# Order and waits of the GpSimd set-up fills in the projection phase (ones columns of V, constants, ones rows of the key stacks)

A Trainium2 kernel in raw Bass, reviewed for correctness before it was run.

## The reference

~~~python
import numpy as np
import jax
import jax.numpy as jnp
def _softmax(x, axis=-1):
    return jax.nn.softmax(x, axis=axis)
def _gelu(x):
    return jax.nn.gelu(x, approximate=True)
def _silu(x):
    return jax.nn.silu(x)
def _sigmoid(x):
    return jax.nn.sigmoid(x)
def _layernorm(x, axis=-1, eps=1e-05):
    m = jnp.mean(x, axis=axis, keepdims=True)
    v = jnp.var(x, axis=axis, keepdims=True)
    return (x - m) / jnp.sqrt(v + eps)
def _scatter_add(tgt, idx, src, axis=0):
    return tgt.at[idx].add(src)
def _segment_sum(src, seg, n):
    return jax.ops.segment_sum(src, seg, n)
kernel_name = 'mk_seq_postln_d1_jaxref_r4_95c1f3'
def setup_inputs(seed: int=0):
    np.random.seed(seed)
    _w = jnp.asarray
    def _L0_attn_setup():
        import jax, jax.numpy as jnp
        import numpy as np
        HIDDEN = 256
        HEADS = 16
        HEAD = HIDDEN // HEADS
        def _ternary_weight(key, shape):
            g = jax.random.normal(key, shape, dtype=jnp.float32)
            return jnp.where(jnp.abs(g) < 0.6, 0.0, jnp.sign(g)).astype(jnp.float32)
        def _tlin(x, w, s, b):
            return jnp.einsum('bsh,oh->bso', x, w) * s + b
        key = jax.random.key(seed)
        ks = jax.random.split(key, 10)
        x = jax.random.normal(ks[0], (2, 512, HIDDEN), dtype=jnp.float32)
        d = {'x': x}
        names = ['q', 'k', 'v', 'o']
        for i, n in enumerate(names):
            d[f'w_{n}'] = _ternary_weight(ks[1 + i], (HIDDEN, HIDDEN))
            d[f's_{n}'] = jnp.float32(0.02)
            d[f'b_{n}'] = jax.random.normal(ks[5 + i], (HIDDEN,), dtype=jnp.float32) * 0.02
        return d
    _L0_attn_in = _L0_attn_setup()
    def _L0_ffn_setup():
        import jax, jax.numpy as jnp
        import numpy as np
        BLOCK = 16
        _GRID = jnp.array([0.0, 0.5, 1.0, 1.5, 2.0, 3.0, 4.0, 6.0], dtype=jnp.float32)
        _MID = jnp.array([0.25, 0.75, 1.25, 1.75, 2.5, 3.5, 5.0], dtype=jnp.float32)
        def fp4_quant_dequant(x):
            shape = x.shape
            xb = x.reshape(shape[:-1] + (shape[-1] // BLOCK, BLOCK))
            scale = jnp.max(jnp.abs(xb), axis=-1, keepdims=True) / 6.0
            scale = jnp.maximum(scale, jnp.float32(1e-12))
            xn = xb / scale
            idx = jnp.searchsorted(_MID, jnp.abs(xn))
            q = _GRID[idx] * jnp.sign(xn) * scale
            return q.reshape(shape)
        def fp4_linear(x, w):
            xq = fp4_quant_dequant(x)
            wq = fp4_quant_dequant(w)
            return jnp.einsum('bsk,nk->bsn', xq, wq)
        key = jax.random.key(seed)
        k1, k2, k3, k4 = jax.random.split(key, 4)
        H, I = (256, 704)
        x = jax.random.normal(k1, (4, 1024, H), dtype=jnp.float32)
        w_gate = jax.random.normal(k2, (I, H), dtype=jnp.float32) * 0.02
        w_up = jax.random.normal(k3, (I, H), dtype=jnp.float32) * 0.02
        w_down = jax.random.normal(k4, (H, I), dtype=jnp.float32) * 0.02
        return {'x': x, 'w_gate': w_gate, 'w_up': w_up, 'w_down': w_down}
    _L0_ffn_in = _L0_ffn_setup()
    _d = {'L0_attn_x': _L0_attn_in['x'], 'L0_attn_w_q': _L0_attn_in['w_q'], 'L0_attn_s_q': _L0_attn_in['s_q'], 'L0_attn_b_q': _L0_attn_in['b_q'], 'L0_attn_w_k': _L0_attn_in['w_k'], 'L0_attn_s_k': _L0_attn_in['s_k'], 'L0_attn_b_k': _L0_attn_in['b_k'], 'L0_attn_w_v': _L0_attn_in['w_v'], 'L0_attn_s_v': _L0_attn_in['s_v'], 'L0_attn_b_v': _L0_attn_in['b_v'], 'L0_attn_w_o': _L0_attn_in['w_o'], 'L0_attn_s_o': _L0_attn_in['s_o'], 'L0_attn_b_o': _L0_attn_in['b_o'], 'L0_ffn_w_gate': _L0_ffn_in['w_gate'], 'L0_ffn_w_up': _L0_ffn_in['w_up'], 'L0_ffn_w_down': _L0_ffn_in['w_down']}
    _x0 = _d['L0_attn_x']
    _d['L0_attn_x'] = jax.random.normal(jax.random.fold_in(jax.random.key(seed), 1), (8, 1024, 256), dtype=_x0.dtype)
    del _x0
    return _d
def reference(L0_attn_x, L0_attn_w_q, L0_attn_s_q, L0_attn_b_q, L0_attn_w_k, L0_attn_s_k, L0_attn_b_k, L0_attn_w_v, L0_attn_s_v, L0_attn_b_v, L0_attn_w_o, L0_attn_s_o, L0_attn_b_o, L0_ffn_w_gate, L0_ffn_w_up, L0_ffn_w_down):
    def _L0_attn_ref(x, w_q, s_q, b_q, w_k, s_k, b_k, w_v, s_v, b_v, w_o, s_o, b_o):
        import jax, jax.numpy as jnp
        import numpy as np
        HIDDEN = 256
        HEADS = 16
        HEAD = HIDDEN // HEADS
        def _ternary_weight(key, shape):
            g = jax.random.normal(key, shape, dtype=jnp.float32)
            return jnp.where(jnp.abs(g) < 0.6, 0.0, jnp.sign(g)).astype(jnp.float32)
        def _tlin(x, w, s, b):
            return jnp.einsum('bsh,oh->bso', x, w) * s + b
        B, S, H = x.shape
        def split_heads(t):
            return t.reshape(B, S, HEADS, HEAD).transpose(0, 2, 1, 3)
        q = split_heads(_tlin(x, w_q, s_q, b_q))
        k = split_heads(_tlin(x, w_k, s_k, b_k))
        v = split_heads(_tlin(x, w_v, s_v, b_v))
        scores = jnp.einsum('bhqd,bhkd->bhqk', q, k) / jnp.sqrt(jnp.float32(HEAD))
        attn = jax.nn.softmax(scores, axis=-1)
        ctx = jnp.einsum('bhqk,bhkd->bhqd', attn, v)
        ctx = ctx.transpose(0, 2, 1, 3).reshape(B, S, H)
        return _tlin(ctx, w_o, s_o, b_o)
    def _L0_ffn_ref(x, w_gate, w_up, w_down):
        import jax, jax.numpy as jnp
        import numpy as np
        BLOCK = 16
        _GRID = jnp.array([0.0, 0.5, 1.0, 1.5, 2.0, 3.0, 4.0, 6.0], dtype=jnp.float32)
        _MID = jnp.array([0.25, 0.75, 1.25, 1.75, 2.5, 3.5, 5.0], dtype=jnp.float32)
        def fp4_quant_dequant(x):
            shape = x.shape
            xb = x.reshape(shape[:-1] + (shape[-1] // BLOCK, BLOCK))
            scale = jnp.max(jnp.abs(xb), axis=-1, keepdims=True) / 6.0
            scale = jnp.maximum(scale, jnp.float32(1e-12))
            xn = xb / scale
            idx = jnp.searchsorted(_MID, jnp.abs(xn))
            q = _GRID[idx] * jnp.sign(xn) * scale
            return q.reshape(shape)
        def fp4_linear(x, w):
            xq = fp4_quant_dequant(x)
            wq = fp4_quant_dequant(w)
            return jnp.einsum('bsk,nk->bsn', xq, wq)
        gate = fp4_linear(x, w_gate)
        y = fp4_linear(x, w_up)
        h = jax.nn.silu(gate) * y
        return fp4_linear(h, w_down)
    x = L0_attn_x
    x = _layernorm(x + _L0_attn_ref(x, L0_attn_w_q, L0_attn_s_q, L0_attn_b_q, L0_attn_w_k, L0_attn_s_k, L0_attn_b_k, L0_attn_w_v, L0_attn_s_v, L0_attn_b_v, L0_attn_w_o, L0_attn_s_o, L0_attn_b_o), axis=-1)
    x = _layernorm(x + _L0_ffn_ref(x, L0_ffn_w_gate, L0_ffn_w_up, L0_ffn_w_down), axis=-1)
    return x
_drawn_inputs = setup_inputs
def setup_inputs(seed=0):
    import zlib
    import numpy as np
    out = dict(_drawn_inputs(seed))
    spreads = {}
    factors = {'L0_attn_w_q': 8.0,
     'L0_attn_b_q': 8.0,
     'L0_attn_w_k': 8.0,
     'L0_attn_b_k': 8.0,
     'L0_attn_w_v': 8.0,
     'L0_attn_b_v': 8.0,
     'L0_attn_w_o': 8.0,
     'L0_attn_b_o': 2.899}
    for name, (base, spread) in spreads.items():
        noise = np.random.default_rng([zlib.crc32(name.encode()), seed]).standard_normal(out[name].shape)
        drawn = base * np.exp(spread * noise) if base else spread * noise
        out[name] = jnp.asarray(drawn.astype(out[name].dtype))
    for name, factor in factors.items():
        out[name] = (out[name] * factor).astype(out[name].dtype)
    return out
~~~

## The kernel before

This version failed with a data race:

~~~text
RaceCondition: Serialization hazard (Pool instruction with Q7 core 2 writing SBUF partitions 32-47 then Pool instruction with Q7 core 0 writing SBUF partitions 32-47): the earlier instruction is Pool instruction #7 and engine Pool is only synchronized with Pool instructions through #5 when the current instruction issues; two Q7 cores both reading, or both writing, the same 16 SBUF partitions at the same time can corrupt data and hang the Pool engine (seen on trn2 hardware). Make the Pool engine wait for the earlier instruction's completion before it issues the current one.
Earlier instruction:
I-1454 :  PL TensorScalarAffineSelect out=[dt.float32@ident_set:[[128, 128], [1, 128]]] in=[R[Pool_val_1065353216_1455], dt.float32@ident_set:[[128, 128], [1, 128]]] base=0 pattern=[[-1, 128]] channel_multiplier=1 compare_op=AluOpType.not_equal fill_value=nan  update:S[ident_ready]++1
Current instruction:
I-1465 :  PL Memset out=[dt.float32@ks_set+196608:[[6144, 32], [1, 6144]]] mode=Const constant=1065353216  update:S[ones_ready]++1
~~~

Parts that the change does not touch are left out, as marked.

~~~python
import itertools
import math
from contextlib import ExitStack
from dataclasses import dataclass
from typing import Callable
import concourse.bass as bass
from concourse import mybir
F32 = mybir.dt.float32
F32R = mybir.dt.float32r
BF16 = mybir.dt.bfloat16
ALU = mybir.AluOpType
ACT = mybir.ActivationFunctionType
AX = mybir.AxisListType
P = 128
BANK = 512
NB, S, H = 8, 1024, 256
T = NB * S
NH, D = 16, 16
I = 704
BLK = 16
HC = H // P
GH = 4
NG = NH // GH
AV = 32
GP = GH // 2
HALF = P // 2
PARTS_Q = (0, 0, 1)
PARTS_K = (0, 1, 0)
SLOTS = len(PARTS_Q)
DV = D + 1
NTILES = T // P
KR = SLOTS * D
KM = KR + 2
SCORE_ORDER = (1, 3, 0, 2)
RING = 3
PR = 3
PAIRS = 3
LOADS = 16 * 4 * SLOTS
NGR = NB * NG
QH = S // BANK
SB = 16
MU = GH * (S // P)
AHEAD = 4
LEAD = 2 * AHEAD
ARRIVED = 64
EPS = 1e-5
STEP = 2.0 ** 22
BEND = (STEP / 6.0) ** 0.5
FLAT = STEP * 4.0 / 3.0
NUDGE = 1.0 - 2.0 ** -22
PRODUCTS = ((0, 0), (0, 1), (1, 0))
MIDS = ((0.25, 0.5), (0.75, 0.5), (1.25, 0.5), (1.75, 0.5), (2.5, 1.0), (3.5, 1.0), (5.0, 2.0))
# ... lines 53 to 121 left out
                at = half * HALF + KR + part
                sp.dma_start(qs[at:at + 1, i.slot(RING)].bitcast(F32).rearrange("a j (t q) -> a (j t) q", q=P),
                             self.mrow[rows, part].bitcast(F32)).then_inc(self.arrived, 16)
def build(nc, x, w_q, s_q, b_q, w_k, s_k, b_k, w_v, s_v, b_v, w_o, s_o, b_o, w_gate, w_up, w_down, out):
    x_tok = x.rearrange("b s h -> (b s) h")
    out_tok = out.rearrange("b s h -> (b s) h")
    qk_dram = nc.dram_tensor("qk_parts", [2, 2, NB, H, S], F32, kind="Internal").ap()
    ctx_dram = nc.dram_tensor("ctx_raw", [NG, P, T], F32, kind="Internal").ap()
    rden_dram = nc.dram_tensor("rden", [NH, T], F32, kind="Internal").ap()
    with ExitStack() as ctx:
        sb = lambda name, shape, dt=F32: ctx.enter_context(nc.sbuf_tensor(name, shape, dt))
        sem = lambda name: ctx.enter_context(nc.semaphore(name))
        local = lambda inner: lambda name, shape, dt=F32: inner.enter_context(nc.sbuf_tensor(name, shape, dt))
        ps = ctx.enter_context(nc.psum_tensor("ps", [P, 8, BANK], F32))
        ident = sb("ident", [P, P])
        wT = sb("wT", [P, 2, HC, H])
        s_all = sb("s_all", [P, 4])
        b_col = sb("b_col", [P, 2, HC])
        b_row = sb("b_row", [P, 2, H])
        amax_w = sb("amax_w", [P, 3, 8 * H // BLK])
        rcp_w = sb("rcp_w", [P, 3, 8 * H // BLK])
        numbers = sb("numbers", [P, 4])
        qs = sb("qs", [P, RING, GP, S], F32R)
        ks = sb("ks", [P, RING, GP, S], F32R)
        stack_in = [sem(f"stack_in{j}") for j in range(RING)]
        negmax = sb("negmax", [P, RING, MU])
        mrow = sb("mrow", [MU, 2, P], F32R)
        craw = sb("craw", [P, QH, BANK])
        sums = sb("sums", [GH * SB, QH, BANK // SB])
        maxima_out = MaximaOut(mrow, sem("mrow_psum"), sem("mrow_chain"), sem("mrow_in"))
        qk_stored = [sem(f"qk_stored{j}") for j in range(2)]
        craw_stored = [sem(f"craw_stored{j}") for j in range(QH)]
        rden_ready = sem("rden_ready")
        rden_stored = sem("rden_stored")
        c_in = [sem(f"c_in{j}") for j in range(PAIRS)]
        x_in = [sem(f"x3_in{j}") for j in range(PAIRS)]
        weights_in = [sem(f"weights_in{j}") for j in range(4)]
        qk_consts_in = sem("qk_consts_in")
        vo_consts_in = sem("vo_consts_in")
        ffn_w_in = [sem(f"ffn_w_in{j}") for j in range(3)]
        first_maxima = sem("first_maxima")
        qk_float = sem("qk_float")
        v_ready = sem("v_ready")
        wt_ready = sem("wt_ready")
        wt_split = sem("wt_split")
        scales_done = sem("scales_done")
        with ExitStack() as inner:
            sbi = local(inner)
            vals = sbi("vals", [P, NTILES, NH, DV])
            first = project(nc, sbi, sem, x_tok, (w_q, w_k, w_v, w_o), (s_q, s_k, s_v, s_o), (b_q, b_k, b_v, b_o),
                            (w_gate, w_up, w_down), amax_w, rcp_w, scales_done, qk_dram, vals, ps, ident, wT, s_all, b_col, b_row, numbers, weights_in, qk_consts_in,
                            vo_consts_in, qs, ks, stack_in, negmax, maxima_out, qk_stored, first_maxima, qk_float,
                            v_ready)
        cin = sb("cin", [P, PAIRS, 2, HC, 2 * P])
        xin = sb("xin3", [P, PAIRS, 2, H])
        wguT = sb("wguT", [P, 2, HC, 2 * I], F32R)
        wdT = sb("wdT", [P, (I + P - 1) // P, H])
        buffers = feed_buffers(sb)
        room = sb("room", [P, PR * GH * BANK])
        with ExitStack() as inner:
            second = attend(nc, local(inner), sem, room, qk_dram, vals, ctx_dram, rden_dram, ps, ident,
                            (w_gate, w_up, w_down), amax_w, rcp_w, scales_done, ffn_w_in, wguT, wdT, qs, ks, stack_in, negmax, maxima_out,
                            qk_stored, first_maxima, qk_float, v_ready, wt_ready, wt_split, craw, sums, craw_stored,
                            rden_ready, rden_stored, x_tok, cin, xin, c_in, x_in)
        third = feed(nc, sb, sem, room, buffers, x_tok, ctx_dram, rden_dram, out_tok, ps, ident, wT, s_all, b_row,
                     wguT, wdT, wt_ready, wt_split, numbers, sums, craw_stored, rden_ready, rden_stored, cin, xin,
                     c_in, x_in)
        with nc.Block() as block:
            @block.sync
            def _(sp):
                first.sync(sp)
                second.sync(sp)
                third.sync(sp)
            @block.gpsimd
            def _(pool):
                first.gpsimd(pool)
                second.gpsimd(pool)
                third.gpsimd(pool)
            @block.tensor
            def _(pe):
                first.tensor(pe)
                second.tensor(pe)
                third.tensor(pe)
            @block.scalar
            def _(act):
                first.scalar(act)
                second.scalar(act)
                third.scalar(act)
            @block.vector
            def _(dve):
                first.vector(dve)
                second.vector(dve)
                third.vector(dve)
def project(nc, sb, sem, x_tok, ws, ss, bs, ffn_ws, amax_w, rcp_w, scales_done, qk_dram, vals, ps, ident, wT, s_all, b_col, b_row, numbers, weights_in,
            qk_consts_in, vo_consts_in, qs, ks, stack_in, negmax, maxima_out, qk_stored, first_maxima, qk_float, v_ready):
    C = BANK
    NCH = T // C
    TJ = C // P
    MAX_FROM = S // C + 2
    MAX_PER = 4
    TURN = MAX_FROM + MU // MAX_PER
    LAST = NTILES - S // P
    MX, QK, VV = 2, 4, 6
    w_nat = (vals[:, LAST:].rearrange("p t h d -> p (t h d)")[:, 0:4 * HC * H]
             .rearrange("p (m c h) -> p m c h", m=4, c=HC))
    xh = qs[:, 2].rearrange("p j n -> p (j n)").rearrange("p (s c n) -> p s c n", s=2, c=HC)
    wqk = sb("wqk", [P, 2, 2, HC, H], F32R)
    xin = sb("xin", [P, 2, TJ, H])
    xT = sb("xT", [P, 2, HC, C])
    xl = sb("xl", [P, 2, HC, C], F32R)
    qf = sb("qf", [P, 2, C])
    parts = sb("parts", [P, 2, 4, 2, C], F32R)
    stage = sb("stage", [P, 8 * H])
    stage_in = sem("stage_in")
    halfmax = sb("halfmax", [P, 2, 2, MU])
    ident_zero = sem("ident_zero")
    ident_ready = sem("ident_ready")
    numbers_ready = sem("numbers_ready")
    v_ones = sem("v_ones")
    wT_psum = sem("wT_psum")
    wT_ready = sem("wT_ready")
    w_split = sem("w_split")
    x_in = [sem(f"x_in{j}") for j in range(2)]
    xT_psum = sem("xT_psum")
    xT_ready = sem("xT_ready")
    xh_ready = sem("xh_ready")
    x_split = sem("x_split")
    qk_psum = sem("qk_psum")
    qk_split = sem("qk_split")
    ones_ready = sem("ones_ready")
    v_psum = sem("v_psum")
    max_psum = sem("max_psum0")
    max_read = sem("max_read0")
    max_whole = sem("max_whole0")
    def units(i):
        if i.k < MAX_FROM:
            return []
        first = (i.k - MAX_FROM) * MAX_PER
        return range(first, min(first + MAX_PER, MU + LEAD))
    def unit_at(u):
        group, n = divmod(u, MU)
        return group, n // (2 * GP), (n // 2) % GP, n % 2
    def scale_job(i):
        return {MAX_FROM - 2: 0, MAX_FROM - 1: 1, NCH - 2: 2}.get(i.k)
    def staged(job):
        if job == 2:
            return stage[:, 0:HC * I]
        return stage[0:I // 8, :]
    def chunks():
        return (At(None, k, 2) for k in range(NCH))
    def load_chunk(eng, i):
        eng.dma_start(xin[:, i.slot(2)], x_tok[bass.ds(i.lin(C), C), :].rearrange("(j p) h -> p j h", p=P)
                      ).then_inc(x_in[i.slot(2)], 16)
    def sync(sp):
        def load_weights(m):
            sp.dma_start(w_nat[:, m], ws[m].rearrange("(c p) i -> p c i", p=P)).then_inc(weights_in[m], 16)
        load_weights(0)
        load_chunk(sp, At(None, 0, 2))
        load_weights(1)
        load_weights(2)
        load_chunk(sp, At(None, 1, 2))
        load_weights(3)
        def first_groups(i):
            group = {MAX_FROM - 2: 0, MAX_FROM: 1}.get(i.k)
            if group is not None:
                sp.wait_ge(ones_ready, 2)
                for n in range(S // C):
                    sp.wait_ge(qk_stored[n], 64)
                load_stacks(sp, At(None, group, RING), qk_dram, qs, ks, stack_in)
        def stage_weights(job):
            if job is None:
                return
            wait(sp, scales_done, 3 * job)
            src = (ffn_ws[2].rearrange("(c p) i -> p c i", p=P) if job == 2
                   else ffn_ws[job].rearrange("(j p) h -> p j h", p=I // 8))
            dst = staged(job).rearrange("p (c i) -> p c i", c=src.shape[1])
            sp.dma_start(dst, src).then_inc(stage_in, 16)
        for i in chunks():
            stage_weights(scale_job(i))
            if i.k == TURN:
                maxima_out.into_stack(sp, qs, At(None, 0, RING), first_maxima, 1)
            for m in range(4):
                sp.wait_ge(qk_split, i.lin(4, m + 1))
                half = qk_dram[m // 2].rearrange("t b (c p) n -> b c p t n", p=P)
                half = half[bass.ds(i.turn(2, 1), 1), m % 2, :, :, i.slot(2) * C:(i.slot(2) + 1) * C]
                sp.dma_start(half.rearrange("b p t n -> (b p) t n"),
                             parts[:, i.slot(2), m].bitcast(F32)).then_inc(qk_stored[i.slot(2)], 16)
            first_groups(i)
    def gpsimd(pool):
        nc.gpsimd.memset(ident[:, :], 0.0).then_inc(ident_zero, 1)
        pool.wait_ge(ident_zero, 1)
        nc.gpsimd.affine_select(out=ident[:, :], in_=ident[:, :], compare_op=ALU.not_equal, fill=1.0, base=0,
                                pattern=[[-1, P]], channel_multiplier=1).then_inc(ident_ready, 1)
        for m in range(2):
            pool.dma_start(s_all[:, m:m + 1], ss[m].partition_broadcast(P)).then_inc(qk_consts_in, 16)
            pool.dma_start(b_col[:, m], bs[m].rearrange("(c p) -> p c", p=P),
                           allow_slow_non_contiguous=True).then_inc(qk_consts_in, 16)
        for m in range(2, 4):
            pool.dma_start(s_all[:, m:m + 1], ss[m].partition_broadcast(P)).then_inc(vo_consts_in, 16)
            pool.dma_start(b_row[:, m - 2], bs[m].partition_broadcast(P)).then_inc(vo_consts_in, 16)
        for half in range(2):
            top = half * HALF
            nc.gpsimd.memset(ks[top + P // 4:top + HALF, :, :, :].bitcast(F32), 1.0).then_inc(ones_ready, 1)
        nc.gpsimd.memset(vals[:, 0:LAST, :, D:DV], 1.0).then_inc(v_ones, 1)
        for n, value in enumerate((EPS, -0.5, 1e-12, FLAT)):
            nc.gpsimd.memset(numbers[:, n:n + 1], value).then_inc(numbers_ready, 1)
        pool.wait_ge(wT_psum, 4)
        nc.gpsimd.memset(vals[:, LAST:, :, D:DV], 1.0).then_inc(v_ones, 1)
    def tensor(pe):
        def weights_by_input(m):
            pe.wait_ge(weights_in[m], 16)
            for c in range(HC):
                for o in range(HC):
                    last = nc.tensor.transpose(ps[:, 2 + m, c * H + o * P:c * H + (o + 1) * P],
                                               w_nat[:, m, o, c * P:(c + 1) * P], ident[:, :])
            last.then_inc(wT_psum, 1)
        def transpose_x(i):
            pe.wait_ge(x_in[i.slot(2)], i.turn(2, 16, 16))
            wait(pe, x_split, i.lin(1))
            for c in range(HC):
                for j in range(TJ):
                    last = nc.tensor.transpose(ps[:, c, j * P:(j + 1) * P],
                                               xin[:, i.slot(2), j, c * P:(c + 1) * P], ident[:, :])
            last.then_inc(xT_psum, 1)
        pe.wait_ge(ident_ready, 1)
        weights_by_input(0)
        transpose_x(At(None, 0, 2))
        for m in range(1, 4):
            weights_by_input(m)
        pe.wait_ge(wT_ready, 4)
        pe.wait_ge(w_split, 2)
        def max_unit(i, k):
            if k >= len(units(i)):
                return
            u = units(i)[k]
            group, t, pair, bank = unit_at(u)
            if u % MU == 0:
                pe.wait_ge(stack_in[group], LOADS)
            if group == 1:
                pe.wait_ge(first_maxima, 1)
            wait(pe, max_read, u)
            for half in range(2):
                rows = slice(half * HALF, half * HALF + KR)
                last = nc.tensor.matmul(ps[:, MX + half, :], qs[rows, group, pair, t * P:(t + 1) * P],
                                        ks[rows, group, pair, bank * BANK:(bank + 1) * BANK],
                                        start=True, stop=True)
            last.then_inc(max_psum, 1)
        def queries_and_keys(i, m):
            wait(pe, qk_float, i.lin(4, m - 1))
            wait(pe, qk_split, i.lin(4, m - 1))
            for n, (a, b) in enumerate(PRODUCTS):
                if m == 0:
                    pe.wait_ge(x_split if b else xh_ready, i.lin(1, 1))
                x_half = xl if b else xh
                for c in range(HC):
                    last = nc.tensor.matmul(ps[:, QK + m % 2, :], wqk[:, a, m // 2, c, (m % 2) * P:(m % 2 + 1) * P],
                                            x_half[:, i.slot(2), c, :], start=n == 0 and c == 0,
                                            stop=n == len(PRODUCTS) - 1 and c == HC - 1)
            last.then_inc(qk_psum, 1)
        def values(i, j):
            if j % 2 == 0:
                wait(pe, v_ready, i.lin(2, j // 2 - 1))
            for c in range(HC):
                last = nc.tensor.matmul(ps[:, VV + j // 2, (j % 2) * H:(j % 2 + 1) * H],
                                        xT[:, i.slot(2), c, j * P:(j + 1) * P], wT[:, 0, c, :],
                                        start=c == 0, stop=c == HC - 1)
            if j % 2 == 1:
                last.then_inc(v_psum, 1)
        for i in chunks():
            if i.plus(1).ok(NCH):
                transpose_x(i.plus(1))
            if i.k == TURN:
                pe.wait_ge(max_whole, 1)
                maxima_out.transpose(nc, ps[:, MX], negmax, ident, At(None, 0, RING))
            pe.wait_ge(xT_ready, i.lin(1, 1))
            queries_and_keys(i, 0)
            max_unit(i, 0)
            queries_and_keys(i, 1)
            queries_and_keys(i, 2)
            max_unit(i, 1)
            queries_and_keys(i, 3)
            values(i, 0)
            max_unit(i, 2)
            values(i, 1)
            values(i, 2)
            max_unit(i, 3)
            values(i, 3)
    def scalar(act):
        def copy_xT(i):
            act.wait_ge(xT_psum, i.lin(1, 1))
            if i.plus(2).ok(NCH):
                load_chunk(act, i.plus(2))
            wait(act, v_psum, i.lin(2, -2))
            nc.scalar.activation(xh[:, i.slot(2)], ps[:, 0:2, :], ACT.Copy).then_inc(xh_ready, 1)
            nc.scalar.activation(xT[:, i.slot(2)], ps[:, 0:2, :], ACT.Copy).then_inc(xT_ready, 1)
        def copy_weights(m):
            act.wait_ge(wT_psum, m + 1)
            dst = wqk[:, 0, m] if m < 2 else wT[:, m - 2]
            nc.scalar.activation(dst, ps[:, 2 + m, :].rearrange("p (c o) -> p c o", c=HC),
                                 ACT.Copy).then_inc(wT_ready, 1)
        copy_weights(0)
        copy_xT(At(None, 0, 2))
        for m in range(1, 4):
            copy_weights(m)
        act.wait_ge(qk_consts_in, 64)
        for i in chunks():
            if i.plus(1).ok(NCH):
                copy_xT(i.plus(1))
            wait(act, qk_stored[i.slot(2)], i.turn(2, 64))
            for m in range(4):
                act.wait_ge(qk_psum, i.lin(4, m + 1))
                wait(act, qk_split, i.lin(4, m - 1))
                nc.scalar.activation(qf[:, m % 2], ps[:, QK + m % 2, :], ACT.Identity,
                                     bias=b_col[:, m // 2, m % 2:m % 2 + 1],
                                     scale=s_all[:, m // 2:m // 2 + 1])
                nc.scalar.activation(parts[:, i.slot(2), m, 0], ps[:, QK + m % 2, :], ACT.Identity,
                                     bias=b_col[:, m // 2, m % 2:m % 2 + 1],
                                     scale=s_all[:, m // 2:m // 2 + 1]).then_inc(qk_float, 1)
    def vector(dve):
        def take_max(i, k):
            if k < len(units(i)):
                u = units(i)[k]
                group, t, pair, bank = unit_at(u)
                dve.wait_ge(max_psum, u + 1)
                both = halfmax[:, group, bank].rearrange("p (a n) -> p a n", a=2)
                nc.vector.tensor_reduce(both[:, :, pair * (S // P) + t:pair * (S // P) + t + 1], ps[:, MX:MX + 2, :],
                                        AX.X, ALU.max, negate=True).then_inc(max_read, 1)
        def whole_max(group, tiles, done):
            whole, first, second = (a.rearrange("p (h t) -> p h t", t=S // P)[:, :, 0:tiles]
                                    for a in (negmax[:, group], halfmax[:, group, 0], halfmax[:, group, 1]))
            dve.wait_ge(max_read, done)
            nc.vector.tensor_tensor(whole, first, second, ALU.min).then_inc(max_whole, 1)
        def split_x(i):
            dve.wait_ge(xh_ready, i.lin(1, 1))
            nc.vector.tensor_tensor(xl[:, i.slot(2)], ps[:, 0:2, :], xh[:, i.slot(2)].bitcast(F32),
                                    ALU.subtract).then_inc(x_split, 1)
        def split_weights(m):
            dve.wait_ge(wT_ready, m + 1)
            nc.vector.tensor_tensor(wqk[:, 1, m], ps[:, 2 + m, :].rearrange("p (c o) -> p c o", c=HC),
                                    wqk[:, 0, m].bitcast(F32), ALU.subtract).then_inc(w_split, 1)
        def split_qk(i, m):
            p = parts[:, i.slot(2), m]
            dve.wait_ge(qk_float, i.lin(4, m + 1))
            nc.vector.tensor_tensor(p[:, 1], qf[:, m % 2], p[:, 0].bitcast(F32),
                                    ALU.subtract).then_inc(qk_split, 1)
        def weight_scales(job):
            if job is None:
                return
            w = staged(job).rearrange("p (n e) -> p n e", e=BLK)
            np_, nb = w.shape[0], w.shape[1]
            dve.wait_ge(stage_in, 16 * (job + 1))
            nc.vector.tensor_reduce(amax_w[0:np_, job, 0:nb], w, AX.X, ALU.max,
                                    apply_absolute_value=True).then_inc(scales_done, 1)
            dve.wait_ge(scales_done, 3 * job + 1)
            nc.vector.tensor_scalar(amax_w[0:np_, job, 0:nb], amax_w[0:np_, job, 0:nb], 1.0 / 6.0, 1e-12,
                                    ALU.mult, ALU.max).then_inc(scales_done, 1)
            dve.wait_ge(scales_done, 3 * job + 2)
            nc.vector.reciprocal(rcp_w[0:np_, job, 0:nb], amax_w[0:np_, job, 0:nb]).then_inc(scales_done, 1)
        def values(i, n):
            dve.wait_ge(v_psum, i.lin(2, n + 1))
            for j in (2 * n, 2 * n + 1):
                last = nc.vector.scalar_tensor_tensor(
                    out=vals[:, i.k * TJ + j, :, 0:D],
                    in0=ps[:, VV + n, (j % 2) * H:(j % 2 + 1) * H].rearrange("p (h d) -> p h d", d=D),
                    scalar=s_all[:, 2:3], in1=b_row[:, 0].rearrange("p (h d) -> p h d", d=D),
                    op0=ALU.mult, op1=ALU.add)
            last.then_inc(v_ready, 1)
        split_weights(0)
        split_x(At(None, 0, 2))
        split_weights(1)
        dve.wait_ge(vo_consts_in, 64)
        dve.wait_ge(wT_psum, 4)
        for i in chunks():
            if i.plus(1).ok(NCH):
                split_x(i.plus(1))
            if i.k == TURN:
                whole_max(0, S // P, MU)
                maxima_out.split(nc, dve, ps[:, MX], At(None, 0, RING), first_maxima)
            split_qk(i, 0)
            take_max(i, 0)
            split_qk(i, 1)
            split_qk(i, 2)
            take_max(i, 1)
            split_qk(i, 3)
            take_max(i, 2)
            values(i, 0)
            take_max(i, 3)
            values(i, 1)
            weight_scales(scale_job(i))
        whole_max(1, LEAD // GH, MU + LEAD)
    return Programs(sync, gpsimd, tensor, scalar, vector)
def ffn_weight_jobs(wgu, wd):
    np_ = wgu.shape[0]
    return [(wgu[:, 0].rearrange("p j (n e) -> p (j n) e", e=BLK), np_, 8 * H // BLK),
            (wgu[:, 1].rearrange("p j (n e) -> p (j n) e", e=BLK), np_, 8 * H // BLK),
            (wd[:, :, :].rearrange("p c (n e) -> p (c n) e", e=BLK), P, HC * I // BLK)]
def invert_sums(nc, dve, i, sums, craw_stored, rden_ready):
    for qh in range(QH):
        dve.wait_ge(craw_stored[qh], i.lin(32, 32))
    nc.vector.reciprocal(sums[:, :, :], sums[:, :, :]).then_inc(rden_ready, 1)
def store_rden(sp, i, rden_dram, sums, rden_ready, rden_stored):
    sp.wait_ge(rden_ready, i.lin(1, 1))
    n = i.lin(1)
    for qh in range(QH):
        dst = rden_dram[bass.ds((n % NG) * GH, GH), bass.ds((n // NG) * S + qh * BANK, BANK)]
        sp.dma_start(dst.rearrange("h (s n) -> h s n", s=SB), sums[:, qh]).then_inc(rden_stored, 16)
# ... lines 528 to 539 left out
def load_stacks(eng, i, qk_dram, qs, ks, stack_in):
    n = i.slot(RING)
    for side, stack, order in ((0, qs, PARTS_Q), (1, ks, PARTS_K)):
        groups = qk_dram[side].rearrange("t b (g j a d) n -> t (b g) a d j n", d=D, a=2, j=GP)
        for j, part in enumerate(order):
            for half in range(2):
                src = groups[part, bass.ds(i.lin(1), 1), half].rearrange("x d j n -> (x d) j n")
                at = half * HALF + j * D
                eng.dma_start(stack[at:at + D, n].bitcast(F32), src).then_inc(stack_in[n], 16)
def attend(nc, sb, sem, room, qk_dram, vals, ctx_dram, rden_dram, ps, ident, ffn_ws, amax_w, rcp_w,
           scales_done, ffn_w_in, wguT, wdT, qs, ks, stack_in, negmax, maxima_out, qk_stored, first_maxima, qk_float, v_ready, wt_ready, wt_split, craw, sums,
           craw_stored, rden_ready, rden_stored, x_tok, cin, xin, c_in, x_in):
    KT = S // P
    ST = QH * KT
    SRING = 3
    MX, SC, PV = 0, 4, 7
    IC = (I + P - 1) // P
    WB = I // 8
    FQ_STEPS = 6 * (2 * len(MIDS) + 5)
# ... lines 559 to 582 left out
    def items():
# ... lines 584 to 588 left out
        yield NGR - 1, None
    item = {which: n for n, which in enumerate(items())}
    def groups():
        return (At(None, k, RING) for k in range(-1, NGR))
# ... lines 593 to 630 left out
    def tensor(pe):
# ... lines 632 to 667 left out
        def values(i, s, half):
# ... lines 669 to 674 left out
            for h in range(GH):
                last = nc.tensor.matmul(ps[h * AV:h * AV + DV, PV, cols],
                                        vals[:, i.k // NG * KT + kt, i.k % NG * GH + h, :],
                                        prob[:, prob_slot(i, s), h, cols], start=kt == 0 and half == 0,
                                        stop=kt == KT - 1 and half == 1)
# ... lines 680 to 784 left out
    def gpsimd(pool):
# ... lines 786 to 794 left out
        for job, half in itertools.product(range(3), range(2)):
# ... lines 796 to 804 left out
            link(nc.gpsimd.tensor_tensor(norm, norm, norm, ALU.mult))
            for m, (mid, gain) in enumerate(MIDS):
                dst = mag if m == 0 else tmp
                link(nc.gpsimd.tensor_scalar(dst, norm, mid * mid, gain, ALU.is_gt, ALU.mult))
# ... lines 809 to 815 left out
def feed_buffers(sb):
    IC = (I + P - 1) // P
    NBX, NBH = H // BLK, I // BLK
# ... lines 819 to 836 left out
def feed(nc, sb, sem, room, buffers, x_tok, ctx_dram, rden_dram, out_tok, ps, ident, wT, s_all, b_row, wguT, wdT,
         wt_ready, wt_split, numbers, sums, craw_stored, rden_ready, rden_stored, cin, xin, c_in, x_in):
    NT = T // P
    IC = (I + P - 1) // P
    DN, WO, HT, GU, XT = 0, 1, 2, 4, 7
    U = 6
    NBX, NBH = H // BLK, I // BLK
# ... lines 844 to 891 left out
    def tensor(pe):
# ... lines 893 to 899 left out
        def gate_and_up(t):
            due(pe, "xqT_ready", t.lin(1, 1))
            due(pe, "h_made", t.lin(1))
            for n0 in range(0, 2 * I, BANK):
                n1 = min(n0 + BANK, 2 * I)
                for n, (a, b) in enumerate(PRODUCTS):
                    for c in range(HC):
                        last = nc.tensor.matmul(ps[:, GU + n0 // BANK, 0:n1 - n0], xqT[:, a, c, :],
# ... lines 908 to 943 left out
    def scalar(act):
# ... lines 945 to 976 left out
        def bend_x(t):
# ... lines 978 to 982 left out
            nc.scalar.activation(xm[:, :], bend_of_x[:, :], ACT.Identity,
                                 bias=numbers[:, 3:4]).then_inc(sems["xm_ready"], 1)
        def bend_h(t):
            n = t.slot(2)
# ... lines 987 to 991 left out
            nc.scalar.activation(hm[:, n], bend_of_h[:, :], ACT.Identity,
                                 bias=numbers[:, 3:4]).then_inc(sems["hm_ready"], 1)
        def copy_xqT(t):
            due(act, "xt_psum", t.lin(1, 1))
# ... lines 996 to 1003 left out
    def vector(dve):
        by = lambda a: a.rearrange("p (n e) -> p n e", e=BLK)
        class Grid:
# ... lines 1007 to 1014 left out
            def scale(self):
                self.after(1)
                n = self.blocks.shape[2]
                nc.vector.scalar_tensor_tensor(out=self.blocks[:, 1], in0=self.blocks[:, 0], scalar=1.0 / 6.0,
                                               in1=numbers[:, 2:3].to_broadcast([P, n]), op0=ALU.mult,
                                               op1=ALU.max).then_inc(self.chain, 1)
            def invert(self):
# ... lines 1022 to 1102 left out
    def gpsimd(pool):
        def power(t, n, chain, name):
            link = Chain(pool, sems[chain], 1, t)
            link(nc.gpsimd.tensor_tensor(rstd[:, n, 0:1], mv[:, n, 1:2], numbers[:, 0:1], ALU.add))
            nc.gpsimd.tensor_tensor(rstd[:, n, 1:2], rstd[:, n, 0:1], numbers[:, 1:2],
                                    ALU.pow).then_inc(sems[name], 1)
            link.close()
# ... lines 1110 to 1153 left out
_INS = ["x", "w_q", "s_q", "b_q", "w_k", "s_k", "b_k", "w_v", "s_v", "b_v", "w_o", "s_o", "b_o"]
def kernel(**inputs):
# ... lines 1156 to 1162 left out
    for name in names:
# ... lines 1164 to 1167 left out
        args.append(nc.dram_tensor(f"in_{name}_dram", a.shape, _mybir.dt.from_np(a.dtype), kind="ExternalInput").ap())
    args.append(nc.dram_tensor("out_0_dram", (NB, S, H), F32, kind="ExternalOutput").ap())
# ... lines 1170 to 1173 left out
~~~

## The change

The change keeps GpSimd fills that start on different partitions from overlapping on the Q7 cores. The full-height fills of `vals` and `numbers` now come first, after a wait on `ident_ready`. The two 32-partition fills of `ks` run only after `v_ones` and `numbers_ready` show those fills complete. A wait on `ones_ready` then separates the `ks` fills from the last full-height fill of `vals`.

~~~diff
--- before.py
+++ after.py
@@ -318,14 +318,18 @@
                            allow_slow_non_contiguous=True).then_inc(qk_consts_in, 16)
         for m in range(2, 4):
             pool.dma_start(s_all[:, m:m + 1], ss[m].partition_broadcast(P)).then_inc(vo_consts_in, 16)
             pool.dma_start(b_row[:, m - 2], bs[m].partition_broadcast(P)).then_inc(vo_consts_in, 16)
+        pool.wait_ge(ident_ready, 1)
+        nc.gpsimd.memset(vals[:, 0:LAST, :, D:DV], 1.0).then_inc(v_ones, 1)
+        for n, value in enumerate((EPS, -0.5, 1e-12, FLAT)):
+            nc.gpsimd.memset(numbers[:, n:n + 1], value).then_inc(numbers_ready, 1)
+        pool.wait_ge(v_ones, 1)
+        pool.wait_ge(numbers_ready, 4)
         for half in range(2):
             top = half * HALF
             nc.gpsimd.memset(ks[top + P // 4:top + HALF, :, :, :].bitcast(F32), 1.0).then_inc(ones_ready, 1)
-        nc.gpsimd.memset(vals[:, 0:LAST, :, D:DV], 1.0).then_inc(v_ones, 1)
-        for n, value in enumerate((EPS, -0.5, 1e-12, FLAT)):
-            nc.gpsimd.memset(numbers[:, n:n + 1], value).then_inc(numbers_ready, 1)
+        pool.wait_ge(ones_ready, 2)
         pool.wait_ge(wT_psum, 4)
         nc.gpsimd.memset(vals[:, LAST:, :, D:DV], 1.0).then_inc(v_ones, 1)
     def tensor(pe):
         def weights_by_input(m):
~~~

## The check

The check is the build for the chip, then a run in the instruction-level simulator with its race detector on. The run must end, and the outputs must be finite and agree with the reference within bounds. The ways it can end:

A. it passes
B. a data race: two accesses to the same memory (SBUF, PSUM or DRAM) that nothing orders, a PSUM bank conflict among them
C. a semaphore race: a wait that different increments can meet, or an increment or clear that is not ordered with a wait and can change what the wait sees
D. deadlock or hang: instructions wait on each other for ever, whether the build finds the cycle, the simulator stops, or the run times out
E. NaN or inf turns up in an output or on the way
F. wrong values: finite, but they differ from the reference by more than the check allows
G. a read of memory that was never written or still holds another tile's data, or an access out of bounds
H. the build refuses the kernel: no space, an operand or instruction that the hardware rules do not allow, or a check of the builder such as low-precision accumulation
I. the chip stops the program with an error

## The review, before the run

**Pool core overlap.** The reported hazard shows that Q7 cores are counted from an instruction's start partition: a fill starting at 32 puts core 0 on partitions 32-47, where a full-height fill uses core 2.
- Identity to full-height fills: both start at 0, and `pool.wait_ge(ident_ready, 1)` orders them as well.
- Full-height to `ks` fills: `v_ones` has one increment so far and `numbers_ready` has four. The waits for 1 and 4 cover all five fills, and `ident_ready` covers the affine select.
- First to second `ks` fill: partitions 32-63, then 96-127. Cores 0 and 1 serve both, and no 16-partition block is shared, so no wait is needed.
- `ks` fills to the last `vals` fill: `pool.wait_ge(ones_ready, 2)` covers both.
- Later Pool work: the visible operands start at partition 0, and the visible FFN weight steps go through `link`. Some operands are hidden.

**Semaphore counts.** At the Pool wait for `v_ones` 1, the second increment has not been issued. `numbers_ready` 4 and `ones_ready` 2 are final totals. No new wait can be met by a different increment.

**Deadlock.** The path to `ones_ready` needs only Pool's own fills. The wait on `wT_psum` still comes after it, and PE reaches `wT_psum` 4 from weight loads, `ident_ready`, the first x chunk and that chunk's slots. Sync needs `ones_ready` only at chunk 2. No cycle.

**Aliasing.** `w_nat` lies in `vals[:, LAST:]`, tiles 56-63, using 2048 of 2176 elements per partition. The earlier fill covers `0:LAST`, which is disjoint. The LAST fill still waits for all four weight transposes.

**Readers of the fills.** Nothing outside Pool waits on `v_ones` or `numbers_ready`.
- For `vals[:, 0:LAST]` the new order supplies a chain: v_ones, `ks` fill, `sp.wait_ge(ones_ready, 2)`, stack loads, `stack_in`, PE. The old order had no such chain through `ones_ready`.
- For `vals[:, LAST:]`, PE needs it only in batch 7, groups 28-31. Ordering must come through the quantised FFN weights that Pool hands on during attention. That code is hidden, but the weight tensors reuse storage of earlier `vals` batches, which suggests a handoff before then.
- `numbers` now precedes `ones_ready` too.

**Stack rows.** The fill writes rows 32-63 and 96-127 of every ring slot. The loads then replace rows 32-47 and 96-111, after `ones_ready`. Rows 48-49 and 112-113 keep 1.0, as the maxima rows need. Values and numerics are unchanged.

**Rest of the projection.**
- `qk_stored` waits of 64 are safe. ACT waits for the previous use of a slot before refilling `parts`, so chunk 2's stores cannot stand in for chunk 0's.
- `transpose_x(i+1)` could overwrite banks 0-1 under ACT's `xT` copy. For chunk 0, `wT_ready` 4 covers it. Later, `qk_float` seen at m=3 of the previous chunk implies that copy is done.
- SBUF: about 16.2k persistent floats plus 37.0k for the projection, about 53.2k per partition, just under 208 KiB. Nothing was added.

**Least trust.** `split_x` waits only on `xh_ready` and then reads `ps[:, 0:2, :]`, while ACT's next activation copies the same banks into `xT`. Nothing orders these two reads. The Trainium skill's PSUM page says a ScalarE read and a VectorE read of one bank and quadrant collide. A checker that counts read against read would stop here. The previous failure came so early that it says nothing about this place. The pattern predates the change, and the two reads do not conflict as data. This and the hidden ordering of the LAST ones column keep B substantial.

Every Pool overlap visible in the changed area is closed.

A 0.57, B 0.27, C 0.03, D 0.03, E 0.02, F 0.04, G 0.02, H 0.01, I 0.01

Forecast: A

## The result

The version failed with a data race.

~~~text
PsumBankConflict: PSUM bank conflict (core 0): DVE READ(ps) and the earlier Activation READ(ps) both use PSUM bank 0, partitions 0-31, and nothing orders them: the earlier instruction is Activation instruction #4 and engine DVE is only synchronized with Activation instructions through #3. Two engines may not access one 2048-byte PSUM bank within the same 32-partition quadrant at the same time, reads included and whether or not their bytes overlap (here partitions 0-127 on Activation and 0-127 on DVE): the bank is one single-ported RAM per partition and the hardware does not arbitrate. On trn2 the NEFF runs to completion and NRT reports TRAINIUM_NC_ERROR_TYPE_PSUM_COLLISION (NRT_EXEC_COMPLETED_WITH_ERR, code 1004), a colliding read can return corrupted data and a colliding Activation or DVE write is mostly dropped; measured for every pairing of a PE write, an Activation read or write and a DVE read or write in one block, clean across quadrants and across banks. Order the two with a semaphore wait, or put them on different banks. (neuron-cc's scheduler fences such pairs, in a pass concourse does not run; Tile serializes the accesses to each PSUM bank.)
Prior Instruction I-19000 : ACT Activation out=[dt.float32@xT_set:[[2048, 128], [1, 1024]]] in=[dt.float32@ps_set:[[4096, 128], [1, 1024]], 0, 1, 0] func=ActivationFunctionType.Copy  update:S[xT_ready]++1
Current Instruction I-26962 : DVE TensorTensor wait:S[xh_ready]>=1 out=[dt.float32r@xl_set:[[2048, 128], [1, 1024]]] in=[dt.float32@ps_set:[[4096, 128], [1, 1024]], dt.float32@qs_set+4096:[[6144, 128], [1, 1024]]] op=AluOpType.subtract  update:S[x_split]++1
~~~

## The repair

A later version passed the same check. Against the failing version:

~~~diff
--- before.py
+++ after.py
@@ -335,19 +335,19 @@
         def weights_by_input(m):
             pe.wait_ge(weights_in[m], 16)
             for c in range(HC):
                 for o in range(HC):
                     last = nc.tensor.transpose(ps[:, 2 + m, c * H + o * P:c * H + (o + 1) * P],
                                                w_nat[:, m, o, c * P:(c + 1) * P], ident[:, :])
             last.then_inc(wT_psum, 1)
         def transpose_x(i):
             pe.wait_ge(x_in[i.slot(2)], i.turn(2, 16, 16))
-            wait(pe, x_split, i.lin(1))
+            wait(pe, xT_ready, i.lin(1))
             for c in range(HC):
                 for j in range(TJ):
                     last = nc.tensor.transpose(ps[:, c, j * P:(j + 1) * P],
                                                xin[:, i.slot(2), j, c * P:(c + 1) * P], ident[:, :])
             last.then_inc(xT_psum, 1)
         pe.wait_ge(ident_ready, 1)
         weights_by_input(0)
         transpose_x(At(None, 0, 2))
         for m in range(1, 4):
@@ -404,18 +404,19 @@
             queries_and_keys(i, 2)
             max_unit(i, 1)
             queries_and_keys(i, 3)
             values(i, 0)
             max_unit(i, 2)
             values(i, 1)
             values(i, 2)
             max_unit(i, 3)
             values(i, 3)
+        pe.wait_ge(v_ones, 2)
     def scalar(act):
         def copy_xT(i):
             act.wait_ge(xT_psum, i.lin(1, 1))
             if i.plus(2).ok(NCH):
                 load_chunk(act, i.plus(2))
             wait(act, v_psum, i.lin(2, -2))
             nc.scalar.activation(xh[:, i.slot(2)], ps[:, 0:2, :], ACT.Copy).then_inc(xh_ready, 1)
             nc.scalar.activation(xT[:, i.slot(2)], ps[:, 0:2, :], ACT.Copy).then_inc(xT_ready, 1)
         def copy_weights(m):
@@ -450,20 +451,20 @@
                 both = halfmax[:, group, bank].rearrange("p (a n) -> p a n", a=2)
                 nc.vector.tensor_reduce(both[:, :, pair * (S // P) + t:pair * (S // P) + t + 1], ps[:, MX:MX + 2, :],
                                         AX.X, ALU.max, negate=True).then_inc(max_read, 1)
         def whole_max(group, tiles, done):
             whole, first, second = (a.rearrange("p (h t) -> p h t", t=S // P)[:, :, 0:tiles]
                                     for a in (negmax[:, group], halfmax[:, group, 0], halfmax[:, group, 1]))
             dve.wait_ge(max_read, done)
             nc.vector.tensor_tensor(whole, first, second, ALU.min).then_inc(max_whole, 1)
         def split_x(i):
-            dve.wait_ge(xh_ready, i.lin(1, 1))
-            nc.vector.tensor_tensor(xl[:, i.slot(2)], ps[:, 0:2, :], xh[:, i.slot(2)].bitcast(F32),
+            dve.wait_ge(xT_ready, i.lin(1, 1))
+            nc.vector.tensor_tensor(xl[:, i.slot(2)], xT[:, i.slot(2)], xh[:, i.slot(2)].bitcast(F32),
                                     ALU.subtract).then_inc(x_split, 1)
         def split_weights(m):
             dve.wait_ge(wT_ready, m + 1)
             nc.vector.tensor_tensor(wqk[:, 1, m], ps[:, 2 + m, :].rearrange("p (c o) -> p c o", c=HC),
                                     wqk[:, 0, m].bitcast(F32), ALU.subtract).then_inc(w_split, 1)
         def split_qk(i, m):
             p = parts[:, i.slot(2), m]
             dve.wait_ge(qk_float, i.lin(4, m + 1))
             nc.vector.tensor_tensor(p[:, 1], qf[:, m % 2], p[:, 0].bitcast(F32),
~~~

## Which parts matter

Each of these was run through the same check:

- only the part of the repair at lines 344 to 344 (from `wait(pe, x_split, i.lin(1))`) of the failing version: failed with a data race, as before
- only the part of the repair at lines 413 to 413 (from `def scalar(act):`) of the failing version: failed with a data race, as before
- only the part of the repair at lines 459 to 460 (from `dve.wait_ge(xh_ready, i.lin(1, 1))`) of the failing version: failed with a data race ("RaceCondition: Single-core race (core 0) / READ(vals) without proper synchronization with prior op WRITE(vals) which is Pool instruction #23, but this READ is only synchronized with Pool instructions through #22. / Prior Instruction I-1477 :  PL Memset wait:S[wT_psum]>=4 out=[dt.float32@vals_set+15248:[[17408, 128], [17, 128]]] mode=Const constant=1065353216  update:S[v_ones]++1")
- the repair without its part at lines 344 to 344 (from `wait(pe, x_split, i.lin(1))`) of the failing version: passed the check
- the repair without its part at lines 413 to 413 (from `def scalar(act):`) of the failing version: failed with a data race ("RaceCondition: Single-core race (core 0) / READ(vals) without proper synchronization with prior op WRITE(vals) which is Pool instruction #23, but this READ is only synchronized with Pool instructions through #22. / Prior Instruction I-1477 :  PL Memset wait:S[wT_psum]>=4 out=[dt.float32@vals_set+15248:[[17408, 128], [17, 128]]] mode=Const constant=1065353216  update:S[v_ones]++1")
- the repair without its part at lines 459 to 460 (from `dve.wait_ge(xh_ready, i.lin(1, 1))`) of the failing version: failed with a data race, as before

## Why

**The fault.** In `copy_xT`, ScalarE reads PSUM banks 0 and 1 twice in a row:
- `nc.scalar.activation(xh[:, i.slot(2)], ps[:, 0:2, :], ACT.Copy).then_inc(xh_ready, 1)`
- `nc.scalar.activation(xT[:, i.slot(2)], ps[:, 0:2, :], ACT.Copy).then_inc(xT_ready, 1)`

In `split_x`, VectorE waits `dve.wait_ge(xh_ready, i.lin(1, 1))` and then reads the same `ps[:, 0:2, :]`. `xh_ready` rises when the first copy ends, and nothing holds ScalarE back from the second. Nothing orders the second copy against VectorE's subtract.

The message says this: VectorE is synchronized with Activation instructions through #3, and #4 is the copy into `xT`. The wait is `S[xh_ready]>=1`, and `xT_set` and `xl_set` carry no offset, so both are slot 0. This fits the first call, `split_x(At(None, 0, 2))`. Both instructions only read PSUM, but the conflict is over the bank, not over bytes.

**Relation to the change.** The Pool reordering did not make this fault, since `copy_xT` and `split_x` are the same in both versions. The Pool hazard reported earlier no longer appears. The version that passes keeps the reordered Pool lines unaltered.

**A second fault behind it.** The last Pool fill, `nc.gpsimd.memset(vals[:, LAST:, :, D:DV], 1.0).then_inc(v_ones, 1)`, has no consumer wait in the code shown. Its offset in the message checks out: tile 56 is 56·16·17 = 15232, plus 16 is 15248. The run with only lines 459 to 460 repaired gets past the bank conflict and stops here. A read of `vals` was synchronized with Pool through #22, while the fill is #23. The quoted text does not name the reader's engine. The visible candidate is the attention matmul on `vals[:, i.k // NG * KT + kt, ...]`, which reaches tiles 56 to 63 from group 28 on. The fact that a PE wait cures it agrees with this.

**What the repair does.**
- Lines 459 to 460 make `split_x` wait on `xT_ready` and read `xT` from SBUF. `split_x` no longer touches banks 0 and 1, so the conflict is cured, not hidden. `xT` is an fp32 copy of the same PSUM data. Its slot is safe to reuse: ScalarE's refill waits on `v_psum`, PE gives that only after `queries_and_keys` has waited on `x_split`, and `x_split` follows VectorE's read. Without this part the run fails as before.
- `pe.wait_ge(v_ones, 2)` after the chunk loop orders PE behind both `vals` fills before its attention program. It is a real ordering. Alone it leaves the bank conflict. The repair without it fails with the `vals` race.
- `wait(pe, xT_ready, i.lin(1))` in `transpose_x` is not needed: the repair without it passes. Once `split_x` waits on `xT_ready`, `x_split` implies it, so the old wait is merely stricter.

**Not settled.** Changing only the semaphore in `split_x`, while still reading PSUM, was not run. Such a wait would also order the two reads. Counting Pool's DMAs and fills on from the affine select, #7 in the earlier message, makes the second `ks` fill #22 and the last `vals` fill #23. That agrees with the review's chain through `ones_ready`, but no message names #22. No run shows the earlier version with its Pool hazard alone removed by other means.

## On a chip

Likely for the bank conflict: the Trainium skill's PSUM page reports that a ScalarE read and a VectorE read overlapping in one bank and quadrant raise `PSUM_COLLISION` and mostly return wrong data, and `xh_ready` releases VectorE while ScalarE is free to run its second copy. No chip run of this kernel is shown. The `vals` race is less likely to do harm, because the fill is issued early and the candidate reader comes at group 28 or later, but that rests on reading the code alone.

## The review in hindsight

The review found the cause and chose another letter. It named `split_x` as the place of least trust, gave both instructions, wrote "Nothing orders these two reads", and cited the page that makes read against read a collision.

The step that went wrong is the discount: "The pattern predates the change, and the two reads do not conflict as data." Neither point closes the suspicion. The review itself had noted that the earlier failure came too early to vouch for this place. The check counts PSUM bank conflicts as races, and the page's rule is about the bank, not the bytes. `split_x` waits on `xh_ready`, and the `xT` copy is the next ScalarE read of the banks, so the code alone was enough for B.

On the last ones column it wrote that ordering "must come through the quantised FFN weights". That was an assumption about code left out above, and the runs show the order was missing. The visible clue was its own finding that nothing outside Pool waits on `v_ones`.

Its account of the Pool waits and the semaphore totals stands: the version that passes keeps the Pool lines. Its argument on the reuse of banks 0 and 1 by `transpose_x` agrees with the code shown, but no run tests it by itself.

## What to carry to other kernels

When one engine reads a PSUM bank twice and signals after the first read, a second engine released by that signal to access the bank can collide with the second read, so check that it waits for the last access to the bank or reads a finished SBUF copy. A run that stopped early has proved nothing about code it did not reach, so an unordered pair found there counts in full. A semaphore that is incremented but never waited on by the consumer deserves a search for the ordering; here the runs found no other order for the last `vals` fill.
